# A change to a kernel

A Trainium2 kernel in Tile for eight cores. Each change is traced through the code before it is run; then its result is given, and at the end why.

## The inputs

From the reference program:

~~~python
kernel_name = 'mk_metaformer_d1_conv_nchw512_r4_dc0041'
~~~

The reference program's inputs, by name, type and shape, before any split over the cores:

~~~text
x: bfloat16 [16, 128, 28, 28]
L0_conv_dw_w: bfloat16 [128, 1, 3, 3]
L0_conv_dw_b: bfloat16 [128]
L0_conv_bn1_g: bfloat16 [128]
L0_conv_bn1_b: bfloat16 [128]
L0_conv_bn1_m: bfloat16 [128]
L0_conv_bn1_v: bfloat16 [128]
L0_conv_pw_w: bfloat16 [128, 128, 1, 1]
L0_conv_pw_b: bfloat16 [128]
L0_conv_bn2_g: bfloat16 [128]
L0_conv_bn2_b: bfloat16 [128]
L0_conv_bn2_m: bfloat16 [128]
L0_conv_bn2_v: bfloat16 [128]
L0_ffn_Wr: bfloat16 [128, 8]
L0_ffn_W1: bfloat16 [8, 128, 512]
L0_ffn_b1: bfloat16 [8, 512]
L0_ffn_W2: bfloat16 [8, 512, 128]
L0_ffn_b2: bfloat16 [8, 128]
~~~

## The kernel

This version passes the check below.

~~~python
import numpy as np
import ml_dtypes
from concourse import bass, mybir
from concourse.libnrt import get_dma_mask_from_physical, logical_to_physical_core_id, CoreAddress
F32 = mybir.dt.float32
BF = mybir.dt.bfloat16
U32 = mybir.dt.uint32
ACT = mybir.ActivationFunctionType
OP = mybir.AluOpType
AX = mybir.AxisListType
NCH = 16
CT = 98
KS = 24
NE = 8
D = 128
TOK = NCH * CT
CAP = 1024
ITERS = 3
KP = 32
PAY = 26
GROUPS = [list(range(8))]
def input_shard_spec():
    return {"x": (("core_a", "core_b", "hbm"), None, None, None)}
def _const_table():
    p = np.arange(128)
    cols = {}
    cols["ident"] = np.eye(128)
    cols["mean"] = np.full((128, 128), 1.0 / 128)
    cols["g8"] = (p[:, None] % 8 == p[None, :] % 8)
    chunk = 4 * (p // 8 % 4) + p // 32
    cols["s16"] = (chunk[:, None] == np.arange(16)[None, :])
    cols["me"] = (p[:, None] % 8 == np.arange(8)[None, :])
    cols["mc4"] = (chunk[:, None] % 4 == np.arange(4)[None, :])
    sel = np.zeros((128, 4, 8))
    sel[p, chunk // 4, p % 8] = 1
    cols["selge"] = sel.reshape(128, 32)
    cols["cent"] = np.eye(128) - 1.0 / 128
    cols["mc16"] = (p[:, None] // 8 == np.arange(16)[None, :])
    cols["io98"] = np.tile(np.arange(98.0)[None, :], (128, 1))
    off, at = {}, 0
    for k, v in cols.items():
        off[k] = (at, at + v.shape[1])
        at += v.shape[1]
    arr = np.concatenate([np.asarray(v, np.float32) for v in cols.values()], 1)
    return arr.astype(ml_dtypes.bfloat16), off
def _const32():
    p = np.arange(128)
    cols = {}
    cols["iop"] = p[:, None].astype(np.float32)
    st = np.zeros((128, ITERS, 3), np.float32)
    for k in range(ITERS):
        for i in range(3):
            st[:, k, i] = (i + 1) * 4.0 ** -(k + 1)
    cols["step"] = st.reshape(128, -1)
    cols["ident"] = np.eye(128)
    cols["g8"] = (p[:, None] % 8 == p[None, :] % 8)
    cols["g8m"] = (p[:, None] % 8 == p[None, :] % 8) / 128.0
    cols["mc16"] = (p[:, None] // 8 == np.arange(16)[None, :])
    cols["io16"] = np.tile(np.arange(16.0)[None, :], (128, 1))
    off, at = {}, 0
    for k, v in cols.items():
        off[k] = (at, at + v.shape[1])
        at += v.shape[1]
    return np.concatenate([np.asarray(v, np.float32) for v in cols.values()], 1), off
def kernel(tc, ins, outs):
    nc = tc.nc
    E = mybir.EngineType
    with tc.sbuf_pool(name="cst", bufs=1) as cst, tc.sbuf_pool(name="wk", bufs=1) as wk, \
            tc.sbuf_pool(name="rot", bufs=4) as rot, tc.psum_pool(name="ps", bufs=2) as ps:
        with tc.manual_schedule(engines={E.PE, E.DVE, E.Activation, E.Pool}):
            _body(tc, nc, ins, outs[0], cst, wk, rot, ps)
def _body(tc, nc, ins, out, cst, wk, rot, ps):
    PE, DV, AC, PO = nc.tensor, nc.vector, nc.scalar, nc.gpsimd
    x_d = ins["x"]
    cb_np, cbo = _const_table()
    cf_np, cfo = _const32()
    cb_d = nc.inline_tensor(cb_np, name="cb_table")
    cf_d = nc.inline_tensor(cf_np, name="cf_table")
    def bo():
        return ps.tile([128, 512], F32, name="o", bufs=3)
    def bh():
        return ps.tile([128, 512], F32, name="h", bufs=3)
    def by():
        return ps.tile([128, 512], F32, name="y", bufs=2)
    x_sb = wk.tile([128, 2, 784], BF, name="x_sb")
    cb = cst.tile([128, cb_np.shape[1]], BF, name="cb")
    cf = cst.tile([128, cf_np.shape[1]], F32, name="cf")
    dw = cst.tile([128, 9], BF, name="dw")
    prow = cst.tile([10, 128], BF, name="prow")
    pw = cst.tile([128, 128], BF, name="pw")
    wr = cst.tile([128, 8], BF, name="wr")
    b2r = cst.tile([128, 128], BF, name="b2r")
    w1 = cst.tile([128, NE, 512], BF, name="w1")
    w1l = cst.tile([128, NE, 512], BF, name="w1l")
    w1p = cst.tile([128, NE, 512], BF, name="w1p")
    w2 = cst.tile([128, NE, 4, 128], BF, name="w2")
    names = ["bn1_v", "bn2_v", "bn1_g", "bn2_g", "dw_b", "bn1_m", "bn1_b", "pw_b", "bn2_m", "bn2_b"]
    def row(eng, n):
        i = names.index(n)
        eng.dma_start(out=prow[i:i + 1, :], in_=ins["L0_conv_" + n][:].unsqueeze(0))
    nc.sync.dma_start(out=x_sb[:, 0, :], in_=x_d[0].rearrange("c h w -> c (h w)"))
    AC.dma_start(out=cb[:], in_=cb_d[:])
    PO.dma_start(out=dw[:], in_=ins["L0_conv_dw_w"][:].rearrange("c o h w -> c (o h w)"))
    nc.sync.dma_start(out=x_sb[:, 1, :], in_=x_d[1].rearrange("c h w -> c (h w)"))
    row(AC, "bn1_v")
    row(AC, "bn2_v")
    AC.preload_act_table_set("natural_log_exp_and_others")
    row(PO, "bn2_g")
    row(PO, "pw_b")
    row(PO, "bn2_m")
    for n in ["bn1_g", "dw_b", "bn1_m", "bn1_b", "bn2_b"]:
        row(nc.sync, n)
    PO.dma_start(out=pw[:], in_=ins["L0_conv_pw_w"][:].rearrange("o i h w -> o (i h w)"))
    PO.dma_start(out=wr[:], in_=ins["L0_ffn_Wr"][:])
    nc.sync.dma_start(out=cf[:], in_=cf_d[:])
    nc.sync.dma_start(out=w1[:], in_=ins["L0_ffn_W1"][:].rearrange("e d f -> d e f"))
    nc.sync.dma_start(out=w1l[0:127, :, :],
                      in_=ins["L0_ffn_W1"][:, 127, :].unsqueeze(0).to_broadcast([127, NE, 512]))
    nc.sync.dma_start(out=w1p[127:128, :, :], in_=ins["L0_ffn_b1"][:].unsqueeze(0))
    nc.sync.dma_start(out=w2[:], in_=ins["L0_ffn_W2"][:].rearrange("e (p t) d -> p e t d", t=4))
    PO.dma_start(out=b2r[:], in_=ins["L0_ffn_b2"][:].unsqueeze(0).to_broadcast([16, 8, 128]))
    def CB(k):
        return cb[:, cbo[k][0]:cbo[k][1]]
    def CF(k):
        return cf[:, cfo[k][0]:cfo[k][1]]
    wsrc = cst.tile([128, 512], BF, name="wsrc")
    DV.memset(wsrc[:], 0.0)
    eps = cst.tile([128, 4], F32, name="eps")
    DV.memset(eps[:, 0:1], 1e-6)
    DV.memset(eps[:, 1:2], 1e-5)
    DV.memset(eps[:, 2:3], float(np.float32(np.e)))
    wcf = cst.tile([128, 8], F32, name="wcf")
    wcb = cst.tile([128, 16], BF, name="wcb")
    xpad = wk.tile([128, 2, 30, 30], BF, name="xpad")
    DV.memset(xpad[:], 0.0)
    hT = [wk.tile([128, 4, 8, KP], BF, name="hT%d" % i) for i in range(3)]
    for t in hT:
        DV.memset(t[:], 0.0)
    xT = wk.tile([CT, NCH, D], BF, name="xT")
    PO.memset(xT[:, :, 127:128], 1.0)
    idxf = wk.tile([128, KP], BF, name="idxf")
    wVp = wk.tile([128, KP], BF, name="wVp")
    PO.memset(idxf[:], -1.0)
    PO.memset(wVp[:], 0.0)
    pay = wk.tile([128, PAY], F32, name="pay")
    PO.memset(pay[:, 24:26], 0.0)
    sel = cst.tile([128, NCH, CT], BF, name="sel")
    PO.tensor_copy(sel[:], CB("s16").unsqueeze(2).to_broadcast([128, NCH, CT]))
    b2c = cst.tile([128, NCH, D], BF, name="b2c")
    def w1sub(e):
        PO.tensor_tensor(w1p[0:127, e, :], w1[0:127, e, :], w1l[0:127, e, :], OP.subtract)
    prm = cst.tile([128, 10], F32, name="prm")
    P_ = {n: prm[:, i:i + 1] for i, n in enumerate(names)}
    sc = cst.tile([128, 8], F32, name="sc")
    bias1, bias2 = sc[:, 0:1], sc[:, 1:2]
    inv = sc[:, 6:8]
    inv1, inv2 = sc[:, 6:7], sc[:, 7:8]
    diag = cst.tile([128, 9, 128], BF, name="diag")
    pws = cst.tile([128, 128], BF, name="pws")
    pwt = cst.tile([128, 128], BF, name="pwt")
    h1 = wk.tile([128, 2, 784], BF, name="h1")
    am = wk.tile([128, 8], F32, name="am")
    pwm = wk.tile([128, 2, 128], BF, name="pwm")
    h2 = wk.tile([128, 2, 784], F32, name="h2")
    xcs, sqs, vps, rss, cps, pps = {}, {}, {}, {}, {}, {}
    def hs(i):
        return slice(392 * i, 392 * i + 392)
    warm = bh()
    for _ in range(7):
        PE.matmul(warm[:, 0:512], lhsT=wsrc[:, 0:128], rhs=wsrc[:], start=True, stop=True)
    def cen(i):
        xcs[i] = bo() if i < 3 else by()
        PE.matmul(xcs[i][:, 0:392], lhsT=CB("cent"), rhs=x_sb[:, i // 2, hs(i % 2)], start=True, stop=True)
    def sq(i):
        sqs[i] = rot.tile([128, 392], BF, name="sq")
        AC.activation(sqs[i][:], xcs[i][:, 0:392], ACT.Square)
    def var(i):
        vps[i] = bh()
        PE.matmul(vps[i][:, 0:392], lhsT=CB("mean"), rhs=sqs[i][:], start=True, stop=True)
    def ln(i):
        rss[i] = rot.tile([128, 392], F32, name="rs")
        AC.activation(rss[i][:], vps[i][:, 0:392], ACT.Ln, bias=eps[:, 0:1])
    def ex(i):
        AC.activation(rss[i][:], rss[i][:], ACT.Exp, scale=-0.5)
    def xhat(i):
        b, hh = divmod(i, 2)
        DV.scalar_tensor_tensor(xpad[:, b, 1 + 14 * hh:15 + 14 * hh, 1:29],
                                xcs[i][:, 0:392].rearrange("p (h w) -> p h w", w=28), inv1,
                                rss[i][:].rearrange("p (h w) -> p h w", w=28), OP.mult, OP.mult)
    def conv(i, t0=0, t1=9):
        b, hh = divmod(i, 2)
        if t0 == 0:
            cps[i] = bo()
        for t in range(t0, t1):
            dy, dx = divmod(t, 3)
            PE.matmul(cps[i][:, 0:392].rearrange("p (h w) -> p h w", w=28), lhsT=diag[:, t, :],
                      rhs=xpad[:, b, 14 * hh + dy:14 * hh + dy + 14, dx:dx + 28], start=t == 0, stop=t == 8)
    def h1e(i):
        b, hh = divmod(i, 2)
        AC.activation(h1[:, b, hs(hh)], cps[i][:, 0:392], ACT.Relu, bias=bias1)
    def max1(i):
        b, hh = divmod(i, 2)
        jk = rot.tile([128, 392], BF, name="jk1")
        DV.tensor_scalar(jk[:], h1[:, b, hs(hh)], 1.0, am[:, i - 1:i] if hh else 0.0, OP.mult, OP.max,
                         accum_out=am[:, i:i + 1])
    def mask1(b):
        DV.scalar_tensor_tensor(pwm[:, b, :], am[:, 2 * b + 1:2 * b + 2].to_broadcast([128, 128]), 4.0, pwt[:],
                                OP.is_ge, OP.mult)
    def pwc(b):
        for hh in range(2):
            i = 2 * b + hh
            pps[i] = bh()
            PE.matmul(pps[i][:, 0:392], lhsT=pwm[:, b, :], rhs=h1[:, b, hs(hh)], start=True, stop=True)
    def h2e(i):
        AC.activation(h2[:, i // 2, hs(i % 2)], pps[i][:, 0:392], ACT.Relu, bias=bias2)
    def max2(i):
        b, hh = divmod(i, 2)
        jk = rot.tile([128, 392], BF, name="jk1")
        DV.tensor_scalar(jk[:], h2[:, b, hs(hh)], 1.0, am[:, 3 + i:4 + i] if hh else 0.0, OP.mult, OP.max,
                         accum_out=am[:, 4 + i:5 + i])
    cm = wk.tile([128, 2, 128], BF, name="cm")
    wcm = wk.tile([128, 2, 16], BF, name="wcm")
    dm = wk.tile([128, 2, 128], BF, name="dm")
    def mk_(dst, src, b):
        DV.scalar_tensor_tensor(dst, am[:, 5 + 2 * b:6 + 2 * b].to_broadcast(list(dst.shape)), 0.001, src,
                                OP.is_ge, OP.mult)
    def maskw(b):
        mk_(cm[:, b, :], CB("cent"), b)
        mk_(wcm[:, b, :], wcb[:], b)
    mkc = wk.tile([128, 2], F32, name="mkc")
    def maskd(b):
        DV.tensor_scalar(mkc[:, b:b + 1], am[:, 5 + 2 * b:6 + 2 * b], 0.001, None, OP.is_ge)
        mk_(dm[:, b, :], CB("ident"), b)
    t32 = wk.tile([128, 4, 2, CT], F32, name="t32")
    def resid(q):
        b, hh = divmod(q, 2)
        sl = slice(392 * hh, 392 * hh + 196)
        DV.scalar_tensor_tensor(t32[:, q, :, :].rearrange("p c j -> p (c j)"), h2[:, b, sl], mkc[:, b:b + 1],
                                x_sb[:, b, sl], OP.mult, OP.add)
    def dummy(tile, n, w=512):
        for _ in range(n):
            PE.matmul(tile[:, 0:w], lhsT=wsrc[:, 0:128], rhs=wsrc[:, 0:w], start=True, stop=True)
    h2h = wk.tile([128, TOK], BF, name="h2h")
    h2l = wk.tile([128, TOK], BF, name="h2l")
    ssq = wk.tile([CT, NCH], F32, name="ssq")
    rstd = wk.tile([CT, NCH], F32, name="rstd")
    LT = wk.tile([CT, NCH, 8], F32, name="LT")
    LP = wk.tile([CT, 4, 4, 8], F32, name="LP")
    xf = x_sb[:].rearrange("p b s -> p (b s)")
    cts = {}
    tk = {}
    def hi_(eng, i):
        if eng is AC:
            AC.activation(h2h[:, hs(i)], pps[i][:, 0:392], ACT.Relu, bias=bias2)
        else:
            eng.tensor_copy(h2h[:, hs(i)], h2[:, i // 2, hs(i % 2)])
    def lo_(eng, i):
        eng.tensor_tensor(h2l[:, hs(i)], h2[:, i // 2, hs(i % 2)], h2h[:, hs(i)], OP.subtract)
    def tok_mm(q, part):
        if part == 0:
            cts[q] = bo() if q < 3 else bh()
        src = (xf, h2h, h2l)[part]
        cen_, wca = (CB("cent"), wcb) if part == 0 else (cm[:, q // 2, :], wcm[:, q // 2, :])
        for k in range(4):
            c = 4 * q + k
            sl = slice(CT * c, CT * c + CT)
            n = 8 if part == 2 else 16
            lo8 = tk["ps"][0:CT, 16 * c:16 * c + n]
            PE.matmul(cts[q][0:CT, 128 * k:128 * k + 128], lhsT=src[:, sl], rhs=cen_,
                      start=part == 0 and k == 0, stop=part == 2 and k == 3)
            if part == 0 and q < 2 or part == 1 and q >= 2:
                PE.matmul(lo8, lhsT=xf[:, sl], rhs=wcb[:], start=c % 8 == 0, stop=False)
            if part:
                PE.matmul(lo8, lhsT=src[:, sl], rhs=wca[:, 0:n], start=False, stop=part == 2 and c % 8 == 7)
    s2 = {}
    def sqa(q, acc):
        s2[q] = rot.tile([CT, 512], F32, name="s2")
        if acc:
            for k in range(4):
                AC.activation(s2[q][:, 128 * k:128 * k + 128], cts[q][0:CT, 128 * k:128 * k + 128], ACT.Square,
                              accum_out=ssq[:, 4 * q + k:4 * q + k + 1])
        else:
            AC.activation(s2[q][:], cts[q][0:CT, :], ACT.Square)
    def red(q):
        DV.tensor_reduce(ssq[:, 4 * q:4 * q + 4], s2[q][:].rearrange("p (k d) -> p k d", d=D), AX.X, OP.add)
    def rst(b):
        bs = slice(8 * b, 8 * b + 8)
        AC.activation(rstd[:, bs], ssq[:, bs], ACT.Ln, bias=eps[0:CT, 1:2], scale=1.0 / D)
        AC.activation(rstd[:, bs], rstd[:, bs], ACT.Exp, scale=-0.5)
    def ltn(b):
        bs = slice(8 * b, 8 * b + 8)
        tv = tk["ps"][0:CT, 128 * b:128 * b + 128].rearrange("p (c h e) -> p c h e", h=2, e=8)
        DV.tensor_reduce(LT[:, bs, :], tv.rearrange("p c h e -> p c e h"), AX.X, OP.add)
    def ltm(b):
        bs = slice(8 * b, 8 * b + 8)
        DV.tensor_tensor(LP[:, :, 2 * b:2 * b + 2, :].rearrange("p r q e -> p q r e"),
                         LT[:, bs, :].rearrange("p (q r) e -> p q r e", r=4),
                         rstd[:, bs].rearrange("p (q r) -> p q r", r=4).unsqueeze(3).to_broadcast([CT, 2, 4, 8]),
                         OP.mult)
    def xte(q, ks=range(4)):
        for k in ks:
            c = 4 * q + k
            AC.activation(xT[:, c, 0:127], cts[q][0:CT, 128 * k:128 * k + 127], ACT.Copy, scale=rstd[:, c:c + 1])
    def xted(q):
        for k in range(4):
            c = 4 * q + k
            DV.tensor_scalar(xT[:, c, 0:127], cts[q][0:CT, 128 * k:128 * k + 127], rstd[:, c:c + 1], None, OP.mult)
    for t in range(9):
        DV.tensor_scalar(diag[:, t, :], CB("ident"), dw[:, t:t + 1], None, OP.mult)
    cen(0)
    cen(1)
    cen(2)
    cen(3)
    sq(0)
    sq(1)
    var(0)
    var(1)
    c0 = bh()
    pp = by()
    PE.matmul(pp[:, 0:10], lhsT=prow[:], rhs=CB("ident")[0:10, 0:10], start=True, stop=True)
    PE.matmul(pp[:, 16:24], lhsT=CB("mean"), rhs=wr[:], start=True, stop=True)
    DV.tensor_copy(prm[:], pp[:, 0:10])
    tl = rot.tile([128, 2], F32, name="tl")
    ln(0)
    ln(1)
    AC.activation(tl[:], prm[:, 0:2], ACT.Ln, bias=eps[:, 1:2])
    ex(0)
    AC.activation(tl[:], tl[:], ACT.Exp, scale=-0.5)
    ex(1)
    sq(2)
    sq(3)
    DV.tensor_mul(inv, tl[:], prm[:, 2:4])
    DV.tensor_scalar(pws[:], pw[:], inv2, None, OP.mult)
    xhat(0)
    DV.tensor_sub(sc[:, 4:5], P_["dw_b"], P_["bn1_m"])
    DV.tensor_sub(sc[:, 5:6], P_["pw_b"], P_["bn2_m"])
    xhat(1)
    dummy(c0, 9)
    PE.matmul(pp[:, 128:256], lhsT=pws[:], rhs=CB("ident"), start=True, stop=True)
    cps[0] = bo()
    for t in range(3):
        PE.matmul(cps[0][:, 0:392].rearrange("p (h w) -> p h w", w=28), lhsT=diag[:, t, :],
                  rhs=xpad[:, 0, 0:14, t:t + 28], start=t == 0, stop=False)
    var(2)
    var(3)
    conv(0, 3)
    DV.scalar_tensor_tensor(bias1, sc[:, 4:5], inv1, P_["bn1_b"], OP.mult, OP.add)
    DV.scalar_tensor_tensor(bias2, sc[:, 5:6], inv2, P_["bn2_b"], OP.mult, OP.add)
    DV.tensor_copy(pwt[:], pp[:, 128:256])
    DV.tensor_sub(wcf[:], wr[:], pp[:, 16:24])
    DV.tensor_copy(wcb[:, 0:8], wcf[:])
    DV.tensor_sub(wcb[:, 8:16], wcf[:], wcb[:, 0:8])
    ln(2)
    ln(3)
    ex(2)
    ex(3)
    xhat(2)
    xhat(3)
    h1e(0)
    conv(1)
    max1(0)
    h1e(1)
    max1(1)
    mask1(0)
    conv(2)
    pwc(0)
    conv(3)
    h1e(2)
    max1(2)
    h2e(0)
    max2(0)
    h2e(1)
    max2(1)
    maskw(0)
    h1e(3)
    max1(3)
    mask1(1)
    PO.tensor_tensor(b2c[:], b2r[:].unsqueeze(1).to_broadcast([128, NCH, D]),
                     CB("s16").unsqueeze(2).to_broadcast([128, NCH, D]), OP.mult)
    w1sub(0)
    w1sub(1)
    hi_(PO, 0)
    lo_(PO, 0)
    hi_(PO, 1)
    lo_(PO, 1)
    w1sub(2)
    tk["ps"] = by()
    tok_mm(0, 0)
    tok_mm(1, 0)
    tok_mm(2, 0)
    pwc(1)
    h2e(2)
    h2e(3)
    max2(2)
    tok_mm(3, 0)
    tok_mm(0, 1)
    tok_mm(1, 1)
    tok_mm(0, 2)
    tok_mm(1, 2)
    hi_(AC, 3)
    max2(3)
    maskw(1)
    hi_(PO, 2)
    lo_(PO, 2)
    lo_(DV, 3)
    w1sub(3)
    w1sub(4)
    w1sub(5)
    w1sub(6)
    w1sub(7)
    tok_mm(2, 1)
    tok_mm(3, 1)
    tok_mm(2, 2)
    tok_mm(3, 2)
    sqa(0, True)
    sqa(1, True)
    rst(0)
    maskd(0)
    maskd(1)
    for q in range(4):
        resid(q)
    xted(0)
    ltn(0)
    ltm(0)
    ltn(1)
    sqa(2, False)
    red(2)
    sqa(3, True)
    rst(1)
    ltm(1)
    l_ps = by()
    dmy = bh()
    dummy(dmy, 6)
    PE.transpose(l_ps[:, 0:CT], LP[:].rearrange("p r q e -> p (r q e)"), CF("ident")[0:CT, 0:CT])
    dummy(dmy, 9)
    xte(1)
    L = wk.tile([128, CT], F32, name="L")
    V, S = pay[:, 0:24], pay[:, 24:25]
    idx = wk.tile([128, KS], U32, name="idx")
    nv0 = wk.tile([128, 1], F32, name="nv0")
    cur = l_ps[:, 0:CT]
    for r in range(3):
        v8 = V[:, 8 * r:8 * r + 8]
        DV.max(v8, cur)
        if r == 0:
            DV.tensor_scalar(nv0[:], V[:, 0:1], -1.0, None, OP.mult)
        if r < 2:
            nxt = rot.tile([128, CT], F32, name="lrep")
            DV.match_replace(nxt[:], v8, cur, -3.0e38)
        DV.max_index(idx[:, 8 * r:8 * r + 8], v8, cur)
        if r < 2:
            cur = nxt[:]
    eL = wk.tile([128, CT], F32, name="eL")
    eV = wk.tile([128, KS], F32, name="eV")
    AC.activation(eL[:], l_ps[:, 0:CT], ACT.Exp, bias=nv0[:], accum_out=S)
    AC.copy(L[:], l_ps[:, 0:CT])
    xte(2)
    AC.activation(eV[:], V, ACT.Exp, bias=nv0[:])
    G = wk.tile([128, 8, PAY], F32, name="G")
    with tc.collective(replica_groups=GROUPS, shared_outs=[G[:]], sems=1) as cc:
        inc = cc.remote_dma_broadcast_einops(G[:], pay[:], remote_sem=cc.sems[0], repeat="R p f -> S p R f")
        cc.wait_inc(cc.sems[0], inc, acquire=[G[:]])
    GV = G[:, :, 0:24]
    AC.preload_act_table_set("gelu_and_others")
    xte(3)
    DV.tensor_copy(idxf[:, 0:KS], idx[:])
    R = wk.tile([128, NE, KS], BF, name="R")
    DV.tensor_tensor(R[:], idxf[:, 0:KS].unsqueeze(1).to_broadcast([128, NE, KS]),
                     CB("me").unsqueeze(2).to_broadcast([128, NE, KS]), OP.mult)
    ix4 = wk.tile([128, 4, KP], BF, name="ix4")
    DV.tensor_tensor(ix4[:], idxf[:].unsqueeze(1).to_broadcast([128, 4, KP]),
                     CB("mc4").unsqueeze(2).to_broadcast([128, 4, KP]), OP.mult)
    Pm = wk.tile([CT, NCH, NE * KS], BF, name="Pm")
    X = wk.tile([128, NE, NCH, KS], BF, name="X")
    ibs, xss = {}, {}
    def cks(j):
        return [8 * (j // 4) + j % 4 + 4 * k for k in range(2)]
    def pmv(j):
        return Pm[:, 8 * (j // 4):8 * (j // 4) + 8, :].rearrange("p (k b) s -> p k b s", b=4)[:, :, j % 4, :]
    def ib_a():
        for j in range(4):
            ibs[j] = bo() if j < 3 else by()
        for k in range(2):
            for j in range(4):
                rs = slice(32 * j, 32 * j + 32)
                PE.matmul(ibs[j][0:CT, 192 * k:192 * k + 192], lhsT=sel[rs, cks(j)[k], :],
                          rhs=R[rs, :, :].rearrange("p e k -> p (e k)"), start=True, stop=True,
                          tile_position=(32 * j, 0))
    def ib(j):
        ibs[j] = bo()
        for k, c in enumerate(cks(j)):
            PE.matmul(ibs[j][0:CT, 192 * k:192 * k + 192], lhsT=sel[:, c, :],
                      rhs=R[:].rearrange("p e k -> p (e k)"), start=True, stop=True)
    def pm(j):
        DV.tensor_scalar(pmv(j), ibs[j][0:CT, 0:384].rearrange("p (k s) -> p k s", k=2),
                         CF("iop")[0:CT, :], None, OP.is_equal)
    def xs(j):
        xss[j] = bh() if j % 2 else by()
        for k, c in enumerate(cks(j)):
            PE.matmul(xss[j][:, 192 * k:192 * k + 192], lhsT=xT[:, c, :], rhs=Pm[:, c, :],
                      start=True, stop=True)
    def xe(j):
        hf, par = divmod(j, 4)
        AC.copy(X[:, :, 8 * hf:8 * hf + 8, :].rearrange("p e (k b) s -> p k b e s", b=4)[:, :, par, :, :],
                xss[j][:, 0:384].rearrange("p (k e s) -> p k e s", k=2, e=NE))
    PT = wk.tile([128, 32, CT], BF, name="PT")
    def ptb(j):
        PO.tensor_scalar(PT[:, j, :], CB("io98"), icol[:, j:j + 1], None, OP.is_equal)
    icol = wk.tile([128, 32], F32, name="icol")
    ic_ps = bh()
    ib_a()
    PE.matmul(ic_ps[:, 0:32], lhsT=ix4[:].rearrange("p c k -> p (c k)"), rhs=CB("selge"), start=True, stop=True)
    pm(0)
    DV.tensor_copy(icol[:], ic_ps[:, 0:32])
    pm(1)
    xs(0)
    xe(0)
    pm(2)
    xs(1)
    xe(1)
    pm(3)
    xs(2)
    xe(2)
    xs(3)
    xe(3)
    st = {}
    def pre_a():
        m78 = wk.tile([128, 2], F32, name="m78")
        DV.tensor_reduce(m78[:], G[:, :, 7:9].rearrange("p r k -> p k r"), AX.X, OP.add)
        st["b_ps"] = bo()
        PE.matmul(st["b_ps"][:, 0:2], lhsT=CF("g8m"), rhs=m78[:], start=True, stop=True)
    def pre_b():
        mm = wk.tile([128, 2], F32, name="mm")
        gg = wk.tile([128, 2], F32, name="gg")
        DV.tensor_copy(mm[:], st["b_ps"][:, 0:2])
        DV.tensor_scalar(gg[:, 1:2], mm[:, 0:1], mm[:, 1:2], 1.9, OP.subtract, OP.mult)
        DV.scalar_tensor_tensor(gg[:, 0:1], gg[:, 1:2], -1.3 / 1.9, mm[:, 0:1], OP.mult, OP.add)
        steps = wk.tile([128, ITERS, 3], F32, name="steps")
        DV.tensor_scalar(steps[:].rearrange("p k i -> p (k i)"), CF("step"), gg[:, 1:2], None, OP.mult)
        st.update(steps=steps, lo=gg[:, 0:1])
    def count_v(k):
        cn = rot.tile([128, 3], BF, name="cn")
        for i in range(3):
            jk = rot.tile([128, 8, KS], BF, name="jk")
            DV.scalar_tensor_tensor(jk[:], GV, st["lo"],
                                    st["steps"][:, k, i:i + 1].unsqueeze(2).to_broadcast([128, 8, KS]),
                                    OP.subtract, OP.is_ge, accum_out=cn[:, i:i + 1])
        st["cn"] = cn
    def count_p(n=3, pad=0):
        st["n_ps"] = bo()
        for _ in range(pad):
            PE.matmul(st["n_ps"][:, 128:512], lhsT=wsrc[:, 0:128], rhs=wsrc[:, 0:384], start=True, stop=True)
        PE.matmul(st["n_ps"][:, 0:n], lhsT=CB("g8"), rhs=st["cn"][:, 0:n], start=True, stop=True)
    def update(k):
        jn = rot.tile([128, 4], F32, name="jn")
        lo2 = rot.tile([128, 1], F32, name="lo2")
        DV.tensor_scalar(jn[:, 0:3], st["n_ps"][:, 0:3], CAP - 0.5, 0.0, OP.is_ge, OP.add, accum_out=jn[:, 3:4])
        DV.scalar_tensor_tensor(lo2[:], jn[:, 3:4], st["steps"][:, k, 0:1], st["lo"], OP.mult, OP.add)
        st["lo"] = lo2[:]
    def gmax_v():
        gm = wk.tile([128, 1], F32, name="gm")
        gmx = wk.tile([128, 16], BF, name="gmx")
        DV.tensor_reduce(gm[:], G[:, :, 0:1], AX.XY, OP.max)
        DV.tensor_scalar(gmx[:], CB("mc16"), gm[:], None, OP.mult)
        st["gmx"] = gmx
    def gmax_p():
        st["g_ps"] = bo()
        PE.matmul(st["g_ps"][:, 0:16], lhsT=CB("g8"), rhs=st["gmx"][:], start=True, stop=True)
    def pre_e():
        ng = wk.tile([128, 1], F32, name="ng")
        m9 = wk.tile([128, 9], F32, name="m9")
        e8 = wk.tile([128, 9], F32, name="e8")
        DV.tensor_reduce(ng[:], st["g_ps"][:, 0:16], AX.X, OP.max)
        DV.tensor_scalar(m9[:, 0:8], G[:, :, 0:1].squeeze(2), ng[:], None, OP.subtract)
        DV.tensor_scalar(m9[:, 8:9], V[:, 0:1], ng[:], None, OP.subtract)
        PO.tensor_tensor(e8[:], eps[:, 2:3].to_broadcast([128, 9]), m9[:], OP.pow)
        st.update(e8=e8)
    def z_v():
        e8 = st["e8"]
        zr = wk.tile([128, 8], F32, name="zr")
        zp = wk.tile([128, 1], F32, name="zp")
        zh = wk.tile([128, 2], BF, name="zh")
        DV.scalar_tensor_tensor(zr[:], e8[:, 0:8], 1.0, G[:, :, 24:25].squeeze(2), OP.mult, OP.mult, accum_out=zp[:])
        DV.tensor_copy(zh[:, 0:1], zp[:])
        DV.tensor_sub(zh[:, 1:2], zp[:], zh[:, 0:1])
        st["zh"] = zh
    def z_p():
        st["z_ps"] = bo()
        PE.matmul(st["z_ps"][:, 0:2], lhsT=CB("g8"), rhs=st["zh"][:], start=True, stop=True)
    eVf = wk.tile([128, KS], F32, name="eVf")
    eLf = wk.tile([128, CT], F32, name="eLf")
    def z_e():
        fz = wk.tile([128, 2], F32, name="fz")
        DV.tensor_reduce(fz[:, 0:1], st["z_ps"][:, 0:2], AX.X, OP.add)
        DV.reciprocal(fz[:, 0:1], fz[:, 0:1])
        DV.tensor_mul(fz[:, 1:2], fz[:, 0:1], st["e8"][:, 8:9])
        DV.tensor_scalar(eVf[:], eV[:], fz[:, 1:2], None, OP.mult)
        DV.tensor_scalar(eLf[:], eL[:], fz[:, 1:2], None, OP.mult)
    Dg = wk.tile([128, 8, KS], F32, name="Dg")
    DVl = wk.tile([128, KS], F32, name="DVl")
    DLl = wk.tile([128, CT], F32, name="DLl")
    s16 = wk.tile([128, 16], F32, name="s16")
    def fin_a():
        w = st["steps"][:, ITERS - 1, 0:1]
        Qv = wk.tile([128, 8, KS], F32, name="Qv")
        q8 = wk.tile([128, 8], F32, name="q8")
        qx = wk.tile([128, 16, 8], F32, name="qx")
        DV.tensor_scalar(Dg[:], GV, st["lo"], None, OP.subtract)
        DV.scalar_tensor_tensor(Qv[:], Dg[:], w, Dg[:], OP.is_lt, OP.mult)
        DV.max(q8[:], Qv[:].rearrange("p r k -> p (r k)"))
        DV.tensor_tensor(qx[:], q8[:].unsqueeze(1).to_broadcast([128, 16, 8]),
                         CF("mc16").unsqueeze(2).to_broadcast([128, 16, 8]), OP.mult)
        st["qx"] = qx
        cn = rot.tile([128, 3], BF, name="cn")
        jk = rot.tile([128, 8, KS], BF, name="jk")
        DV.tensor_scalar(jk[:], Dg[:], w, 0.0, OP.is_ge, OP.add, accum_out=cn[:, 0:1])
        st["cn"] = cn
    def fin_p():
        st["q_ps"] = bo()
        PE.matmul(st["q_ps"][:, 0:128], lhsT=CF("g8"), rhs=st["qx"][:].rearrange("p c i -> p (c i)"),
                  start=True, stop=True)
        count_p(1)
    def fin_b():
        q2 = wk.tile([128, 128], F32, name="q2")
        mi = wk.tile([128, 1], F32, name="mi")
        th = wk.tile([128, 1], F32, name="th")
        thr = wk.tile([128, 1], F32, name="thr")
        qp = st["q_ps"][:, 0:128]
        DV.max(s16[:, 0:8], qp)
        DV.tensor_scalar(DVl[:], V, st["lo"], None, OP.subtract)
        DV.match_replace(q2[:], s16[:, 0:8], qp, -3.0e38)
        DV.tensor_scalar(mi[:], st["n_ps"][:, 0:1], -1.0, CAP - 1.0, OP.mult, OP.add)
        DV.max(s16[:, 8:16], q2[:])
        DV.tensor_scalar(DLl[:], L[:], st["lo"], None, OP.subtract)
        jp = wk.tile([128, 16], F32, name="jp")
        DV.scalar_tensor_tensor(jp[:], CF("io16"), mi[:], s16[:], OP.is_equal, OP.mult, accum_out=th[:])
        DV.scalar_tensor_tensor(thr[:], st["steps"][:, ITERS - 1, 0:1], -1e-6, th[:], OP.mult, OP.add)
        st["thr"] = thr
    PTw = wk.tile([128, 32, CT], BF, name="PTw")
    wd = wk.tile([128, CT], BF, name="wd")
    wcol = wk.tile([128, 32], F32, name="wcol")
    def weights():
        thr = st["thr"]
        DV.scalar_tensor_tensor(wVp[:, 0:KS], DVl[:], thr[:], eVf[:], OP.is_ge, OP.mult)
        wv4 = wk.tile([128, 4, KP], BF, name="wv4")
        DV.tensor_tensor(wv4[:], wVp[:].unsqueeze(1).to_broadcast([128, 4, KP]),
                         CB("mc4").unsqueeze(2).to_broadcast([128, 4, KP]), OP.mult)
        st["wv4"] = wv4
        DV.scalar_tensor_tensor(wd[:], DLl[:], thr[:], eLf[:], OP.is_ge, OP.mult)
    def weights_p():
        wc_ps = bo()
        PE.matmul(wc_ps[:, 0:32], lhsT=st["wv4"][:].rearrange("p c k -> p (c k)"), rhs=CB("selge"),
                  start=True, stop=True)
        DV.tensor_copy(wcol[:], wc_ps[:, 0:32])
    def ptw(eng, g, lo=0, hi=8):
        a, b = 8 * g + lo, 8 * g + hi
        eng.tensor_tensor(PTw[:, a:b, :], PT[:, a:b, :],
                          wcol[:, a:b].unsqueeze(2).to_broadcast([128, hi - lo, CT]), OP.mult)
    Y = wk.tile([128, 4, NE, D], BF, name="Y")
    yps = {}
    def ffn1(u):
        hf, e = divmod(u, NE)
        h = hT[u % 3]
        for pr in range(2):
            hp = bh()
            for k in range(2):
                ft = 2 * pr + k
                PE.matmul(hp[:, 256 * k:256 * k + 192], lhsT=w1p[:, e, :].rearrange("d (p t) -> d p t", t=4)[:, :, ft],
                          rhs=X[:, e, 8 * hf:8 * hf + 8, :].rearrange("p c k -> p (c k)"), start=True, stop=True)
            AC.activation(h[:, 2 * pr:2 * pr + 2, :, 0:KS],
                          hp[:].rearrange("p (t s) -> p t s", t=2)[:, :, 0:192].rearrange(
                              "p t (c k) -> p t c k", k=KS), ACT.Gelu)
    def ffn2(u):
        hf, e = divmod(u, NE)
        h = hT[u % 3]
        yps[u] = by()
        for g in range(2):
            for ft in range(4):
                PE.matmul(yps[u][:, 128 * g:128 * g + 128],
                          lhsT=h[:, ft, 4 * g:4 * g + 4, :].rearrange("p c k -> p (c k)"),
                          rhs=w2[:, e, ft, :], start=ft == 0, stop=ft == 3)
    def yev(u, eng):
        hf, e = divmod(u, NE)
        o_, i_ = Y[:, 2 * hf:2 * hf + 2, e, :], yps[u][:, 0:256].rearrange("p (g d) -> p g d", d=D)
        if eng is DV:
            DV.tensor_copy(o_, i_)
        else:
            AC.copy(o_, i_)
    ob = wk.tile([128, TOK], BF, name="ob")
    cps_ = {}
    def comb_a(hf, g):
        if (hf, g) == (1, 1):
            cps_[3] = [bh(), bh(), by(), by()]
        elif g == 0:
            cps_[2 * hf] = [bo(), bo(), bo(), bh()]
            cps_[2 * hf + 1] = cps_[2 * hf]
    def comb_t(hf, g):
        for si, src in enumerate((xf, h2h)):
            for c4 in range(2, 4):
                c = 8 * hf + 4 * g + c4
                PE.matmul(cps_[2 * hf + g][c4][:, 98 * g:98 * g + 98], lhsT=dm[:, hf, :] if si else CB("ident"),
                          rhs=src[:, CT * c:CT * c + CT], start=si == 0, stop=False)
    def comb_y(hf, g):
        for c4 in range(4):
            c, rs = 8 * hf + 4 * g + c4, slice(32 * c4, 32 * c4 + 32)
            PE.matmul(cps_[2 * hf + g][c4][:, 98 * g:98 * g + 98], lhsT=b2c[rs, c, :], rhs=wd[rs, :],
                      start=c4 < 2, stop=False, tile_position=(32 * c4, 0))
        for e in range(NE):
            for c4 in range(4):
                rs = slice(32 * c4, 32 * c4 + 32)
                PE.matmul(cps_[2 * hf + g][c4][:, 98 * g:98 * g + 98], lhsT=Y[rs, 2 * hf + g, e, :],
                          rhs=PTw[rs, 8 * (2 * hf + g) + e, :], start=False,
                          stop=e == NE - 1, tile_position=(32 * c4, 0))
    def comb_o(hf, g, n=1):
        for c4 in range(4):
            c = 8 * hf + 4 * g + c4
            o_ = ob[:, 784 * hf:784 * hf + 784].rearrange("p (g c j) -> p g c j", g=2, c=4)[:, g:g + n, c4, :]
            i_ = cps_[2 * hf + g][c4][:, 98 * g:98 * g + 98 * n].rearrange("p (g j) -> p g j", j=CT)
            if c4 < 2:
                DV.tensor_tensor(o_, i_, t32[:, 2 * hf + g:2 * hf + g + n, c4, :], OP.add)
            else:
                AC.copy(o_, i_)
    def gx(j):
        xs(j)
        xe(j)
    def dpt(j):
        DV.tensor_scalar(PT[:, j, :], CB("io98"), icol[:, j:j + 1], None, OP.is_equal)
    for j in range(12):
        ptb(j)
    pre_a()
    ib(4)
    ib(5)
    pm(4)
    pre_b()
    count_v(0)
    gmax_v()
    P_, A_, B_ = {}, {}, {}
    P_[0] = [lambda: count_p(3, 3), lambda: pm(5), lambda: update(0), lambda: count_v(1)]
    A_[0] = [lambda: ib(6), lambda: ib(7), gmax_p, pre_e]
    A_[0] += [lambda j=j: ptb(j) for j in range(12, 24)]
    B_[0] = [lambda: gx(4)]
    A_[1] = [count_p, lambda: pm(6), lambda: update(1), lambda: count_v(2)]
    B_[1] = [lambda: gx(5)]
    A_[2] = [count_p, lambda: pm(7), lambda: update(2), fin_a, z_v]
    B_[2] = [lambda: gx(6)]
    B_[3] = [lambda: gx(7)]
    P_[4] = [fin_p, z_p, z_e, fin_b, weights]
    B_[5] = [weights_p, lambda: ptw(PO, 1, 4, 8), lambda: ptw(DV, 0), lambda: ptw(DV, 1, 0, 4)]
    B_[5] += [lambda j=j: ptb(j) for j in range(24, 28)]
    A_[9] = [lambda: comb_a(0, 0), lambda: comb_t(0, 0), lambda: comb_y(0, 0), lambda: comb_t(0, 1),
             lambda: comb_y(0, 1), lambda: comb_o(0, 0, 2)]
    B_[9] = [lambda j=j: dpt(j) for j in range(28, 32)]
    B_[9] += [lambda: ptw(DV, 2, 0, 4), lambda: ptw(PO, 2, 4, 8)]
    B_[11] = [lambda: ptw(DV, 3)]
    B_[14] = [lambda: comb_a(1, 0), lambda: comb_t(1, 0)]
    dvy = {6, 7, 8, 10, 11, 12, 14}
    ffn1(0)
    for u in range(16):
        for f in P_.get(u, []):
            f()
        if u + 1 < 16:
            ffn1(u + 1)
        for f in A_.get(u, []):
            f()
        if u:
            yev(u - 1, DV if u - 1 in dvy else AC)
        ffn2(u)
        for f in B_.get(u, []):
            f()
    yev(15, AC)
    comb_y(1, 0)
    comb_o(1, 0)
    comb_a(1, 1)
    comb_t(1, 1)
    comb_y(1, 1)
    comb_o(1, 1)
    recv = wk.tile([128, 8, TOK], BF, name="recv")
    pid = nc.sync.partition_id()
    pieces = [(0, 784), (784, 392), (1176, 392)]
    with tc.collective(replica_groups=GROUPS, shared_outs=[recv[:]], sems=len(pieces)) as cc:
        for pc, (at, n) in enumerate(pieces):
            hf, q = divmod(at, 784)
            hs_ = slice(at, at + n)
            for arm in tc.SwitchCoreId([mybir.EngineType.Pool], n=128):
                rank = arm.logical % 8
                p0 = logical_to_physical_core_id(arm.logical - rank, arm.node_id_4)
                dst = CoreAddress.from_physical(p0)
                mask = get_dma_mask_from_physical(int(arm) % 128, p0)
                cc.remote_dma(recv[:, rank, hs_], ob[:, hs_], remote_sem=cc.sems[pc], pid=dst.pnc,
                              routing_id=dst.rid, dma_engine_mask=mask)
                if rank == 0:
                    tot = 0
                    for r in range(8):
                        pr = logical_to_physical_core_id(arm.logical + r, arm.node_id_4)
                        tot += bin(get_dma_mask_from_physical(pr, p0)).count("1")
                    cc.wait_inc(cc.sems[pc], tot, acquire=[recv[:, :, hs_]])
            nc.sync.dma_start(out=out[hf:16:2].rearrange("r c h w -> c r (h w)")[:, :, q:q + n],
                              in_=recv[:, :, hs_], cond=pid == 0)
~~~

## The check

Each version is built for the chip and then run in the instruction-level simulator with its race detector on. The run must end, and the outputs must be finite and agree with the reference within bounds. A version can fail by a data race, a semaphore race, a deadlock, NaN or inf, wrong values, a read of memory that it has not written, or a refusal by the build. The simulator fills memory that was never written with NaN and refuses most reads of bytes that still belong to an earlier tile. Tile gives a tile its slot at its first write; tiles of one tag take their slots in the order in which the code first writes them, while other ready work may be reordered; a deadlock over slots is found when the kernel is built.

## Change 1, to the kernel above

~~~diff
--- before.py
+++ after.py
@@ -503,6 +503,12 @@
         hf, par = divmod(j, 4)
         AC.copy(X[:, :, 8 * hf:8 * hf + 8, :].rearrange("p e (k b) s -> p k b e s", b=4)[:, :, par, :, :],
                 xss[j][:, 0:384].rearrange("p (k e s) -> p k e s", k=2, e=NE))
+    st = {}
+    def pre_a():
+        m78 = wk.tile([128, 2], F32, name="m78")
+        DV.tensor_reduce(m78[:], G[:, :, 7:9].rearrange("p r k -> p k r"), AX.X, OP.add)
+        st["b_ps"] = bo()
+        PE.matmul(st["b_ps"][:, 0:2], lhsT=CF("g8m"), rhs=m78[:], start=True, stop=True)
     PT = wk.tile([128, 32, CT], BF, name="PT")
     def ptb(j):
         PO.tensor_scalar(PT[:, j, :], CB("io98"), icol[:, j:j + 1], None, OP.is_equal)
@@ -516,19 +522,18 @@
     xs(0)
     xe(0)
     pm(2)
+    dummy(dmy, 2)
     xs(1)
     xe(1)
     pm(3)
+    dummy(dmy, 2)
     xs(2)
     xe(2)
+    pre_a()
+    ib(4)
+    ib(5)
     xs(3)
     xe(3)
-    st = {}
-    def pre_a():
-        m78 = wk.tile([128, 2], F32, name="m78")
-        DV.tensor_reduce(m78[:], G[:, :, 7:9].rearrange("p r k -> p k r"), AX.X, OP.add)
-        st["b_ps"] = bo()
-        PE.matmul(st["b_ps"][:, 0:2], lhsT=CF("g8m"), rhs=m78[:], start=True, stop=True)
     def pre_b():
         mm = wk.tile([128, 2], F32, name="mm")
         gg = wk.tile([128, 2], F32, name="gg")
@@ -727,26 +732,23 @@
         DV.tensor_scalar(PT[:, j, :], CB("io98"), icol[:, j:j + 1], None, OP.is_equal)
     for j in range(12):
         ptb(j)
-    pre_a()
-    ib(4)
-    ib(5)
-    pm(4)
     pre_b()
     count_v(0)
+    pm(4)
     gmax_v()
     P_, A_, B_ = {}, {}, {}
-    P_[0] = [lambda: count_p(3, 3), lambda: pm(5), lambda: update(0), lambda: count_v(1)]
-    A_[0] = [lambda: ib(6), lambda: ib(7), gmax_p, pre_e]
+    P_[0] = [lambda: count_p(3, 3), lambda: update(0), lambda: count_v(1), lambda: pm(5)]
+    A_[0] = [lambda: ib(6), lambda: ib(7), gmax_p, lambda: gx(4)]
     A_[0] += [lambda j=j: ptb(j) for j in range(12, 24)]
-    B_[0] = [lambda: gx(4)]
-    A_[1] = [count_p, lambda: pm(6), lambda: update(1), lambda: count_v(2)]
+    A_[1] = [lambda: pm(6), lambda: count_p(3, 1), lambda: update(1), lambda: count_v(2), lambda: pm(7), pre_e]
     B_[1] = [lambda: gx(5)]
-    A_[2] = [count_p, lambda: pm(7), lambda: update(2), fin_a, z_v]
+    A_[2] = [lambda: count_p(3, 1), lambda: update(2), fin_a, z_v]
     B_[2] = [lambda: gx(6)]
     B_[3] = [lambda: gx(7)]
-    P_[4] = [fin_p, z_p, z_e, fin_b, weights]
-    B_[5] = [weights_p, lambda: ptw(PO, 1, 4, 8), lambda: ptw(DV, 0), lambda: ptw(DV, 1, 0, 4)]
-    B_[5] += [lambda j=j: ptb(j) for j in range(24, 28)]
+    A_[4] = [fin_p, fin_b]
+    A_[5] = [z_p, z_e, weights]
+    B_[6] = [weights_p, lambda: ptw(PO, 1, 4, 8), lambda: ptw(DV, 0), lambda: ptw(DV, 1, 0, 4)]
+    B_[6] += [lambda j=j: ptb(j) for j in range(24, 28)]
     A_[9] = [lambda: comb_a(0, 0), lambda: comb_t(0, 0), lambda: comb_y(0, 0), lambda: comb_t(0, 1),
              lambda: comb_y(0, 1), lambda: comb_o(0, 0, 2)]
     B_[9] = [lambda j=j: dpt(j) for j in range(28, 32)]
@@ -776,7 +778,7 @@
     comb_o(1, 1)
     recv = wk.tile([128, 8, TOK], BF, name="recv")
     pid = nc.sync.partition_id()
-    pieces = [(0, 784), (784, 392), (1176, 392)]
+    pieces = [(392 * k, 392) for k in range(4)]
     with tc.collective(replica_groups=GROUPS, shared_outs=[recv[:]], sems=len(pieces)) as cc:
         for pc, (at, n) in enumerate(pieces):
             hf, q = divmod(at, 784)
~~~

### Trace

1. Hunks in order.
 - (a) `st = {}` and `pre_a` move above `PT`. They touch `m78`, `G` and one "o" tile, `b_ps`.
 - (b) Two `dummy(dmy, 2)` calls join the `xs` chain, writing the "h" tile `dmy`. `pre_a()`, `ib(4)`, `ib(5)` move before `xs(3)`.
 - (c) The old call site loses `pre_a`, `ib(4)`, `ib(5)`. `pm(4)` goes after `count_v(0)`.
 - (d) The P_/A_/B_ tables change: `gx(4)` to A_[0], `pre_e` and `pm(7)` to A_[1], `count_p(3, 1)` twice, the final threshold work and `weights` to A_[4] and A_[5], `weights_p` and the first `ptw` calls to B_[6].
 - (e) `pieces` becomes four slices of 392, so `sems=len(pieces)` is 4.

2. Names, hunk (a). Does `pre_a` run before something it needs? `G`, `CF`, `wk` and `bo` exist before `ib_a()`. `pre_a` is called after `xe(2)`, and the only `st = {}` precedes it, so `b_ps` is not wiped. `pre_b`, still defined below, reads `st["b_ps"]` when called later. The bytes of `G` are claimed by `cc.wait_inc(cc.sems[0], inc, acquire=[G[:]])`, written earlier than the new read. Could the earlier wait close a loop between cores? The send needs `pay`: V from `DV.max` and S from the `eL` activation, both before the collective on their engines. No `PE` instruction behind `pre_a` feeds any core's send. Closed.

3. "h" tag (3 slots), hunk (b). `dmy` now lives until the second extra `dummy`. Order of first writes: pps[2], pps[3], cts[3], dmy, ic_ps, xss[1], xss[3], then the `hp` tiles. Does xss[1] need the slot of `dmy` while `dmy` still has a use behind `xs(1)`?
 - dmy takes the slot of pps[2], read last by `h2e(2)`.
 - ic_ps takes that of pps[3], read last by `hi_(AC, 3)`.
 - xss[1] takes that of cts[3], read last by `xte(3)`, which stands before `xe(0)` on the ACT queue.
 - xss[3] can take at worst that of dmy, whose last matmul precedes `xs(2)` on PE.
 - The first `hp` needs a slot beside those of xss[1] and xss[3]: cts[3], dmy and ic_ps are all done by then, ic_ps with `DV.tensor_copy(icol[:], ic_ps[:, 0:32])`, before `pm(1)`.
 Three tiles are live at once at most (dmy, ic_ps, xss[1]), exactly the slots available. Had one more "h" tile come before the second dummy, it would have stuck; none does.

4. The dummies themselves: `dummy` uses `start=True, stop=True` into `dmy`, 512 fp32 columns, one bank. The Trainium skill's page on PSUM says such a start clears has_written bits over its own bank and quadrants only. No other live tile is in that bank, and nobody reads `dmy`. `wsrc` was memset. Closed.

5. "o" tag (3 slots), s0..s2, by hand, with the release that each tile needs:
 - b_ps s0 after pm(0); ib4 s1 after pm(1); ib5 s2 after pm(2). All three are before `pre_a` on DVE.
 - u=0: n_ps s0 after `mm` in `pre_b`; ib6 s1 after `pm(4)`, now before the loop; ib7 s0 after `update(0)`; g_ps s2 after `pm(5)`, last in P_[0].
 - u=1: n_ps s1 after `pm(6)`, which A_[1] puts first; ib7 and g_ps remain live.
 - u=2: n_ps s1 again, after `update(1)`, in A_[1].
 - u=4: q_ps s0 after `pm(7)`, in A_[1]; the final n_ps s2 after `pre_e`, in A_[1].
 - u=5: z_ps s1 after `update(2)`.
 - u=6: wc_ps s0 after `fin_b`.
 - u=9: the three `bo()` of `comb_a` find s2, s1, s0 released by `fin_b`, `z_e` and the `wcol` copy.
 Suspicion: `count_p` at u=1 takes a slot before ib6 is read? `lambda: pm(6), lambda: count_p(3, 1)` closes it; the old order depended on `g_ps` being read by `pre_e` in A_[0], and the new one moved `pm(6)` ahead in exchange.

6. "y" tag (2 slots). l_ps, ibs[3], xss[0], xss[2], then xss[4] (now before yps[0]), yps[0], yps[1], yps[2], xss[6], yps[3]. xss[4] finds a slot with ibs[3] and xss[0] read, by `pm(3)` and `xe(0)`; yps[0] follows xss[2], read by `xe(2)`. yps[1] at u=1 needs `xe(4)`, issued in A_[0]. yps[2] needs `yev(0)` at u=1. xss[6] needs `yev(1)`, early in u=2. yps[3] needs `xe(6)`, issued in B_[2] before `ffn2(3)`; yps[4] needs `yev(2)`. Each release is ahead of its taker.

7. Engine waits for `gx(4)`: PE `xs(4)` waits for DVE `pm(4)`, which waits for `ib(4)`, issued before `xs(3)`. ACT `xe(4)` follows the gelus of `ffn1(1)` and waits only for `xs(4)`. No loop. `gx(5)` needs `pm(5)` (P_[0]); `gx(6)` and `gx(7)` need `pm(6)` and `pm(7)` (A_[1]). All fill X's second half by u=3, while the first reader, `ffn1(8)`, is issued at u=7.

8. Threshold data, through `st`. At P_[0] `count_p` reads `cn` of `count_v(0)`; `update(0)` sets `lo` before `count_v(1)`. A_[1]: `count_p` takes the cn of `count_v(1)`, then `update(1)`, `count_v(2)`. A_[2]: `count_p`, `update(2)`, `fin_a`, which replaces `cn`. A_[4]: `fin_p` calls `count_p(1)` on that `cn`; `fin_b` reads `q_ps`, `n_ps`, `lo`. Does the new single pad dirty the counts? It writes columns 128:512 from `wsrc[:, 0:384]`; the counts sit in 0:3 with their own start, and `update` reads only 0:3. "cn" has four tiles for four buffers.

9. Z chain: `z_v` (A_[2]) reads `st["e8"]`, set by `pre_e` (A_[1]). `pre_e` reads `g_ps`, written by `gmax_p` (A_[0]) from `gmx` (before the loop). The Pool `pow` stands behind the ptb calls 12 to 23, which need only `icol`. `z_e` precedes `weights` in A_[5], so `eVf` and `eLf` exist; `thr`, `DVl` and `DLl` come from `fin_b` at u=4.

10. PTw: B_[6] `ptw(DV, 0)` and group 1 read PT 0..15 and `wcol`, written by `ptb` to 23 and `weights_p`. `comb_y(0, 0)` and `comb_y(0, 1)` run at u=9. `ptw(DV, 3)` at u=11 reads PT 24..31, from B_[6] and `dpt` in B_[9]. `wd` comes at u=5. Every writer is first.

11. Pieces: at = 0, 392, 784, 1176 give (hf, q) = (0,0), (0,392), (1,0), (1,392). The union is 0..1567 with no overlap, the same bytes as before; out columns q..q+392 stay within 784. Each piece has its own `cc.sems[pc]`, indices 0..3 of 4; `tot` counts one transfer per sender per piece, as the per-piece mask fixes. That also meets the skill's DMA page advice of one semaphore per in-flight slot. `ob` 0..783 is completed by `comb_o(0, 0, 2)` at u=9, before any send. Rank 0's wait on a piece never holds back the other ranks' sends, and each output DMA reads only the acquired slice.

12. Weighing: no new operand changes dtype, partition range or bank, and arithmetic is unchanged. The riskiest access is the long-lived `dmy` next to ic_ps and xss[1]; `xte(3)` ahead of `xe(0)` frees the third slot. Next is `count_p` at u=1, closed by `pm(6)` before it. The forecast is a pass.

Verdict before the run: it passes the check (chance of passing: 91 in 100).

### Result

The version passed the check.

## Why change 1 passed

A near version deadlocked:

~~~text
concourse.bass_interp.DeadlockException: Deadlock detected!
Tile o_739 (needed by I-740, InstMatmult from kernel.py::557) is waiting for a slot of tag 'o' (without tag= or offset=, a tile's tag is its name) of pool 'ps' (bufs=3); all of that tag's slots are held by o_698, o_701, o_704.
If the tiles on a line above must be live at the same time, raise bufs= for their tag or give some of them another tag.
Core 0, ins I-741, InstMatmult from kernel.py::558 deadlocked waiting for instruction I-740, InstMatmult from kernel.py::557 to start in instruction I-741
[cut]
~~~

From that version to this one:

~~~diff
--- before.py
+++ after.py
@@ -741,7 +741,7 @@
     A_[0] = [lambda: ib(6), lambda: ib(7), gmax_p, lambda: gx(4)]
     A_[0] += [lambda j=j: ptb(j) for j in range(12, 24)]
-    A_[1] = [lambda: count_p(3, 1), lambda: update(1), lambda: count_v(2), lambda: pm(6), pre_e]
+    A_[1] = [lambda: pm(6), lambda: count_p(3, 1), lambda: update(1), lambda: count_v(2), lambda: pm(7), pre_e]
     B_[1] = [lambda: gx(5)]
-    A_[2] = [lambda: count_p(3, 1), lambda: update(2), fin_a, lambda: pm(7), z_v]
+    A_[2] = [lambda: count_p(3, 1), lambda: update(2), fin_a, z_v]
     B_[2] = [lambda: gx(6)]
     B_[3] = [lambda: gx(7)]
~~~

The tightest place is tag "o" of pool `ps`, `bufs=3`, at u=1. A_[0] first writes three "o" tiles, from `ib(6)`, `ib(7)` and `gmax_p`. Their readers are `pm(6)`, `pm(7)` and `pre_e`, all in A_[1]. `count_p(3, 1)` there needs a slot, and `update(1)` on DVE waits for its counts.

This version puts `pm(6)` ahead of `update(1)`. Its input is already written, so it frees the slot of `ib(6)` and PE proceeds. `pm(7)` then frees its own before u=2.

The near version had `[lambda: count_p(3, 1), lambda: update(1), lambda: count_v(2), lambda: pm(6), pre_e]`, with `pm(7)` in A_[2]. All three readers stood behind `update(1)` on DVE's queue, `update(1)` waited for the count, and the count waited for a slot. The message says so: `o_739` waits while `o_698`, `o_701` and `o_704` hold every slot. It does not name those tiles; they are likely `ib(6)`, `ib(7)` and the `gmax_p` tile, and I-740 and I-741, on adjacent lines, are likely the single pad matmul and the count matmul of u=1.

The deciding rule comes from the message and the code: a tile's first write waits while all slots of its tag are held, so at least one of those slots must be released by accesses that do not queue behind that write or behind an instruction that waits for that tile. That moving `pm(6)` alone would suffice is not run.

On a chip. No chip run of this version is shown, and a pass in the simulator leaves that open.

The trace in hindsight. Step 5 decided it, naming `count_p` at u=1 and the early `pm(6)`. False there: "the old order depended on `g_ps` being read by `pre_e`"; the old A_[1] also had `pm(6)` before `update(1)`, so either release would do. Step 3, "it would have stuck", is false: the `icol` copy frees ic_ps before `pm(1)` without needing dmy. Its trio "(dmy, ic_ps, xss[1])" is not live at once either: `xs(1)` reads what `pm(1)` writes, and `pm(1)` stands behind that copy on DVE. Step 3's list also leaves out xss[5] and xss[7], which take "h" tiles. Step 11, "`tot` counts one transfer per sender", is false: it sums `bin(...).count("1")`, the set mask bits, over 8 senders. The pass settles the slot doubts at the build and the four-piece doubts in the simulator.

To carry over. When accesses of pool tiles are reordered around a new tile of the same tag, list the live tiles against `bufs` and check that for at least one of them every remaining read or write stands ahead, on its own engine's queue, of the new tile's first write and of any instruction that waits for the new tile.
